# A change to a kernel

A Trainium2 kernel in raw Bass. Each change is traced through the code before it is run; then its result is given, and at the end why.

## The inputs

The reference program's inputs, by name, type and shape:

~~~text
x: float32 [2, 1024, 256]
ctx_1024: float32 [2, 77, 256]
g_xattn: float32 [1]
g_ffn: float32 [1]
L0_xattn_Wq: float32 [256, 256]
L0_xattn_bq: float32 [256]
L0_xattn_Wk: float32 [256, 256]
L0_xattn_bk: float32 [256]
L0_xattn_Wv: float32 [256, 256]
L0_xattn_bv: float32 [256]
L0_ffn_gamma: float32 [256]
L0_ffn_beta: float32 [256]
L0_ffn_router_w: float32 [8, 256]
L0_ffn_W1: float32 [8, 256, 1024]
L0_ffn_W2: float32 [8, 1024, 256]
~~~

## The kernel

This version passes the check below. Parts that the changes do not touch are left out, as marked.

~~~python
from contextlib import ExitStack
import concourse.bass as bass
from concourse import mybir
ALU = mybir.AluOpType
ACT = mybir.ActivationFunctionType
AX = mybir.AxisListType
F32, F16, BF16, I32 = mybir.dt.float32, mybir.dt.float16, mybir.dt.bfloat16, mybir.dt.int32
P = 128
B, S, D = 2, 1024, 256
C = 77
KD = D // P
NT = B * S // P
G = 4
NG = NT // G
E, H = 8, 1024
HC = H // P
CX = C + E
TOP = 2
PAIRS = TOP * NT
GAP = 3
TILES = max(GAP * k + min((TOP * B * S + (E - k) * (P - 1)) // P, (E - k) * B * S // P) for k in range(E))
EPS = 1e-5
TEMP = 1.5
BETA = 1.0 / D ** 0.5
FILL = [[0], [1], [2], [], [3]]
ROUTING_UPPER = [4, 5]
LATE_LOWER = [[4], [5], [], [6], [7], [], [8], [9], [], [10], [11], [], [12], [13], [], [14], [15]]
LATE_UPPER = [[n for n in ns if n not in ROUTING_UPPER] for ns in LATE_LOWER]
W_SCALE, X_SCALE, H_SCALE = 64.0, 16.0, 16.0
CHUNK = KD * H
NW = 2 * E
AHEAD = 3
PEELED = len(LATE_LOWER)
WARM = [20, 8, 4, 4, 8, 12, 4]
UNUSED = TOP * B * S
SURE = 37
BODY = 6
def gated_attention_moe(nc, x, ctx, g_x, g_f, wq, bq, wk, bk, wv, bv, gamma, beta, router, w1, w2, out):
    with ExitStack() as stack:
        def sb(name, shape, dt=F32):
            return stack.enter_context(nc.sbuf_tensor(name, shape, dt))
        def sem(name):
            return stack.enter_context(nc.semaphore(name))
        u_rows = nc.dram_tensor("u_rows", [B * S, D], F32, kind="Internal").ap()
        z_rows = nc.dram_tensor("z_rows", [B * S + GAP * P, D], F32, kind="Internal").ap()
        w_rows = nc.dram_tensor("w_rows", [UNUSED + GAP * P, 1], F32, kind="Internal").ap()
        ps = stack.enter_context(nc.psum_tensor("ps", [P, 8, 512], F32))
        w = sb("w", [P, AHEAD * CHUNK + NW * 2 * CHUNK], F16)
        w_hi, w_lo = w[:, 0:NW * 2 * CHUNK], w[:, AHEAD * CHUNK:]
        def raw(n):
            return w_lo[:, n * 2 * CHUNK:(n + 1) * 2 * CHUNK].bitcast(F32)
        def half(which, n):
            return which[:, n * 2 * CHUNK:n * 2 * CHUNK + CHUNK]
        never_loaded = w[:, CHUNK:2 * CHUNK].bitcast(F32)
        setup = sb("setup", [P, 3072])
        xs = sb("xs", [P, NT, D])
        arena = sb("arena", [P, 7168])
        def view(start, cols, dt=F32):
            return arena[:, start:start + cols].bitcast(dt) if dt != F32 else arena[:, start:start + cols]
        xT = view(1024, KD * 512).rearrange("p (k t) -> p k t", k=KD)
        ub = view(3072, 2 * G * D).rearrange("p (n i d) -> p n i d", n=2, i=G)
        pr = view(5120, 2 * G * C).rearrange("p (n i c) -> p n i c", n=2, i=G)
        pT = view(5760, 512)
        wq_sb = setup[:, 0:512].rearrange("p (k n) -> p k n", k=KD)
        wk_sb = setup[:, 512:1024].rearrange("p (k n) -> p k n", k=KD)
        wv_sb = setup[:, 1024:1536].rearrange("p (k n) -> p k n", k=KD)
        wqT = setup[:, 1536:2048].rearrange("p (m d) -> p m d", m=KD)
        xn = [ap.rearrange("p (i d) -> p i d", i=G) for ap in (view(0, G * D), setup[:, 0:G * D])]
        ctxT = setup[:, 2048:2048 + KD * B * C].rearrange("p (k c) -> p k c", k=KD)
        kT = setup[:, 2368:2368 + KD * B * C].rearrange("p (k c) -> p k c", k=KD)
        ctx_sb = never_loaded[:, 0:512].rearrange("p (b d) -> p b d", b=B)
        rows = never_loaded[:, 512:768]
        at_tile = view(0, PAIRS * TILES // 2, BF16).rearrange("p (k t a) -> p k t a", k=TOP, t=NT)
        coded = view(800, PAIRS * 2 * TILES // 2, BF16).rearrange("p (k t c a) -> p k t c a", k=TOP, t=NT, c=2)
        at_lane = view(2400, PAIRS * P // 2, BF16).rearrange("p (n b) -> p n b", n=PAIRS)
        tot = view(4448, E * NT).rearrange("p (e t) -> p e t", e=E)
        cum = view(4576, E * NT).rearrange("p (e t) -> p e t", e=E)
        pos = view(4704, NT * E).rearrange("p (t e) -> p t e", e=E)
        picked = view(4832, PAIRS * E).rearrange("p (k t e) -> p k t e", k=TOP, t=NT)
        ecmp = view(5088, TILES * E)[0:1].rearrange("p (a e) -> p a e", a=TILES)
        slot = view(5488, 3 * PAIRS).rearrange("p (n c) -> p n c", n=3)
        slot_i = view(5584, 3 * PAIRS, I32).rearrange("p (n c) -> p n c", n=3)
        code = view(5680, 2 * TILES).rearrange("p (n c) -> p n c", n=2)
        dstf = view(5780, 2 * TILES).rearrange("p (n c) -> p n c", n=2)
        etab_f = view(5880, TILES)[0:1]
        slot_i2 = view(5930, TILES, I32)
        tile_no = view(6800, TILES)
        unused_row = view(6850, -(-TILES // GAP) * GAP)
        latest_no = view(6904, -(-TILES // GAP) * GAP)
        zeros = view(7112, GAP)
        pair, src, dst = view(6960, TILES, I32), view(7010, TILES, I32), view(7060, TILES, I32)
        ug = view(0, 3 * D).rearrange("p (s d) -> p s d", s=3)
# ... lines 93 to 99 left out
        ident = sb("ident", [P, P])
        before = sb("before", [P, P], BF16)
        ones_b = sb("ones_b", [P, P], BF16)
        ones_f = sb("ones_f", [P, P])
        lane_no = sb("lane_no", [P, P], BF16)
        choice_lane = sb("choice_lane", [P, TOP])
        expert_no = sb("expert_no", [P, G, E])
# ... lines 107 to 123 left out
        def score_bank(g):
            return ps[:, 2 + 4 * (g % 2), 0:G * CX].rearrange("p (i c) -> p i c", i=G)
        lg_x = sb("lg_x", [P, 2, G, E])
        gb16 = sb("gb16", [P, KD, 2])
        stats = sb("stats", [P, G, 6])
        mv = sb("mv", [P, 2, 2, G, 2])
        var1 = sb("var1", [P, 2, G])
        rstd1 = sb("rstd1", [P, 2, G])
        var2 = sb("var2", [P, 2, NG, G])
        rstd2 = sb("rstd2", [P, 2, NG, G])
        less_mean = sb("less_mean", [P, NG, G])
        u_bias = sb("u_bias", [P, NG, G])
        res_scale = sb("res_scale", [P, 3, NG, G])
        x_bias = res_scale[:, 0, 0:2]
        small = sb("small", [P, 4, G])
        lg = sb("lg", [P, G, E])
        top = sb("top", [P, NT, E])
        top_no = sb("top_no", [P, NT, E], mybir.dt.uint32)
        sel = sb("sel", [P, TOP, NT, E])
        sel_sum = sb("sel_sum", [P, NT * E], BF16)
        edge = sb("edge", [P, E + 1])
        ecnt = sb("ecnt", [P, 4, E])
        ecnt_i = sb("ecnt_i", [P, 2, E], I32)
        slot_w = sb("slot_w", [P, 3])
        etab = sb("etab", [1, TILES + 1], I32)
        smx = sb("smx", [P, 2, NT])
        wts = sb("wts", [P, TOP, NT])
        x_in = [sem(f"x_in{g}") for g in range(NG)]
        rows_in, wq_in, wk_in, wv_in, vectors_in = (sem(n) for n in ("rows_in", "wq_in", "wk_in", "wv_in", "vectors_in"))
        x_biased = sem("x_biased")
        w_in = [sem(f"w_in{n}") for n in range(NW)]
        const_made, const_chain, edge_made, pad_written = (
            sem(n) for n in ("const_made", "const_chain", "edge_made", "pad_written"))
        w_hi_made, w_lo_made = sem("w_hi_made"), sem("w_lo_made")
        setup_pe, setup_copied, vectors_made = sem("setup_pe"), sem("setup_copied"), sem("vectors_made")
        ident_made, gates_made = sem("ident_made"), sem("gates_made")
        stats1, pow1, xn_made = sem("stats1"), sem("pow1"), sem("xn_made")
        x_turned, xT_made = sem("x_turned"), sem("xT_made")
        scored, centred, exped = sem("scored"), sem("centred"), sem("exped")
        p_turned, pT_made, attended = sem("p_turned"), sem("pT_made"), sem("attended")
        x2_made, stats2, pow_chain, pow2, pow3, u_made = (sem(n) for n in ("x2_made", "stats2", "pow_chain", "pow2", "pow3", "u_made"))
        warm_made, res_coded = sem("warm_made"), sem("res_coded")
        u_written = [sem(f"u_written{g}") for g in range(NG)]
        rg_summed, rg_centred, u_logits_read = sem("rg_summed"), sem("rg_centred"), sem("u_logits_read")
        logits_done, ranked = sem("logits_done"), sem("ranked")
        counted, coded_made, coded_out, index_made = (sem(n) for n in ("counted", "coded_made", "coded_out", "index_made"))
        res_made = sem("res_made")
        w_centred, w_exped = sem("w_centred"), sem("w_exped")
        at_tile_made, lanes_made, etab_made, codes_made = (
            sem(n) for n in ("at_tile_made", "lanes_made", "etab_made", "codes_made"))
        dve_step = sem("dve_step")
        gathered = [sem(f"gathered{s}") for s in range(3)]
        scattered = [sem(f"scattered{s}") for s in range(3)]
        uT_ready, xf_made, xh_made, x_ready = sem("uT_ready"), sem("xf_made"), sem("xh_made"), sem("x_ready")
        h_ready, silu_done = sem("h_ready"), sem("silu_done")
        hh_made, split_done = sem("hh_made"), sem("split_done")
        y_ready, y_out = sem("y_ready"), sem("y_out")
        z_written, weights_made, w_written, dst_made, all_added, out_written = (
            sem(n) for n in ("z_written", "weights_made", "w_written", "dst_made", "all_added", "out_written"))
        weighed = [sem(f"weighed{s}") for s in range(3)]
        w1_in = [sem(f"w1_in{b}") for b in range(2)]
        N_ROWS, N_VECTORS = 6, 3
        N_CONST = 11
        x_view = x.rearrange("b (p i) d -> b p i d", p=P)
        u_view = u_rows.rearrange("(p t) d -> p t d", p=P)
        def group(ap, g):
            return ap[g // 2, :, G * (g % 2):G * (g % 2) + G, :]
        def weight_source(n):
            e = n // 2
            if n % 2 == 0:
                return w1[e].rearrange("(k p) n -> p k n", p=P)
            return w2[e].rearrange("(c p) n -> p c n", p=P)
        def run_tiles(eng, engine, step, finish, more=None):
            for j in range(SURE):
                step(j, j % BODY, j // 3)
            eng.wait_ge(etab_made, 1)
            with eng.If(tiles_used(engine) > SURE):
                if more:
                    more()
                for j in range(SURE, TILES):
                    step(j, j % BODY, j // 3)
                finish(TILES)
            with eng.Else():
                finish(SURE)
        def tiles_used(engine):
            return nc.values_load(etab[0:1, TILES:TILES + 1], engines=(engine,), min_val=0, max_val=TILES,
                                  skip_runtime_bounds_check_because="a count of tiles, which the shapes bound")
        def late(which, j):
            return which[j] if isinstance(j, int) and j < PEELED else []
        block = stack.enter_context(nc.Block())
        @block.sync
        def _(sp):
            def load_x(g):
                sp.dma_start(xs[:, G * g:G * g + G, :], group(x_view, g)).then_inc(x_in[g], 16)
# ... lines 218 to 220 left out
            load_x(1)
            for g in range(2, NG):
                load_x(g)
            def load_weights(n):
                shape = "p (k n) -> p k n"
                sp.dma_start(raw(n).rearrange(shape, k=KD if n % 2 == 0 else HC), weight_source(n)).then_inc(w_in[n], 16)
# ... lines 227 to 234 left out
        def _(pool):
# ... lines 236 to 239 left out
            pool.memset(vectors[:], 0.0).then_inc(vectors_made, 1)
            pool.memset(ones_b[:], 1.0).then_inc(warm_made, 1)
            pool.wait_ge(vectors_made, 1)
            pool.dma_start(bv_sb[0:1], bv.unsqueeze(0)).then_inc(vectors_in, 16)
            pool.dma_start(g_sb[0:1, 0:1], g_x.unsqueeze(0)).then_inc(vectors_in, 16)
            pool.dma_start(g_sb[0:1, 1:2], g_f.unsqueeze(0)).then_inc(vectors_in, 16)
            pool.memset(expo[:], -0.5).then_inc(const_made, 1)
            pool.memset(ones_f[:], 1.0).then_inc(const_made, 1)
            pool.wait_ge(const_made, 1)
            def power_x(g):
                pool.wait_ge(stats1, g + 1)
                pool.tensor_tensor(rstd1[:, g % 2], var1[:, g % 2], expo[:], ALU.pow).then_inc(pow1, 1)
                if g >= 2:
                    pool.wait_ge(pow1, g + 1)
                    pool.tensor_tensor(x_bias[:, g % 2], x_bias[:, g % 2], rstd1[:, g % 2], ALU.mult).then_inc(x_biased, 1)
            def power_x2(g):
                pool.wait_ge(stats2, g + 1)
                pool.tensor_tensor(rstd2[:, 0, g], var2[:, 0, g], expo[:], ALU.pow).then_inc(pow_chain, 1)
                pool.wait_ge(pow_chain, g + 1)
                pool.tensor_tensor(u_bias[:, g], less_mean[:, g], rstd2[:, 0, g], ALU.mult).then_inc(pow2, 1)
                pool.tensor_tensor(rstd2[:, 1, g], var2[:, 1, g], expo[:], ALU.pow).then_inc(pow3, 1)
            power_x(0)
            power_x(1)
            pool.memset(edge[:, 0:1], 0.0).then_inc(edge_made, 1)
            pool.memset(zeros, 0.0).then_inc(edge_made, 1)
            pool.wait_ge(edge_made, 2)
            pool.dma_start(w_rows[UNUSED:UNUSED + GAP * P].rearrange("(p i) o -> p (i o)", p=P),
                           zeros).then_inc(pad_written, 16)
            pool.memset(before[:], 1.0).then_inc(const_chain, 1)
            pool.wait_ge(const_chain, 2)
            pool.affine_select(out=before[:], in_=before[:], compare_op=ALU.is_gt, fill=0.0, base=0,
                               pattern=[[1, P]], channel_multiplier=-1).then_inc(const_made, 1)
            def numbers(ap, pattern, base, channel):
                pool.iota(ap, pattern=pattern, base=base, channel_multiplier=channel,
                          allow_small_or_imprecise_dtypes=True).then_inc(const_made, 1)
            numbers(lane_no[:], [[1, P]], 0, 0)
            numbers(tile_no, [[1, TILES]], 0, 0)
            numbers(latest_no, [[1, -(-TILES // GAP)], [0, GAP]], 0, 0)
            numbers(first_no[:], [[GAP, E]], 0, 0)
            numbers(choice_lane[:], [[P, TOP]], 1, 1)
            numbers(ttile_no[:], [[1, NT]], 0, 0)
            numbers(expert_no[:], [[0, G], [1, E]], 0, 0)
            numbers(unused_row, [[0, -(-TILES // GAP)], [P, GAP]], UNUSED + NT, 1)
            for t in range(NG):
                if t + 2 < NG:
                    power_x(t + 2)
                power_x2(t)
            for k in range(TOP):
                pool.wait_ge(at_tile_made, k + 1)
                pool.tensor_tensor(coded[:, k, :, 1], at_tile[:, k],
                                   ttile_no[:].unsqueeze(2).to_broadcast([P, NT, TILES]), ALU.mult).then_inc(codes_made, 1)
            def gather(j):
                col = min(j, TILES - 1)
                pool.indirect_dma_start(out=ug[:, j % 3], out_offset=None, in_=u_rows,
                                        in_offset=bass.IndirectOffsetOnAxis(ap=src[:, col:col + 1], axis=0)
                                        ).then_inc(gathered[j % 3], 16)
            for g in range(NG):
                pool.wait_ge(u_written[g], 16)
            pool.wait_ge(index_made, 1)
            for j in range(3):
                gather(j)
            def weigh(j):
                pool.indirect_dma_start(out=slot_w[:, j % 3:j % 3 + 1], out_offset=None, in_=w_rows,
                                        in_offset=bass.IndirectOffsetOnAxis(ap=pair[:, j:j + 1], axis=0)
                                        ).then_inc(weighed[j % 3], 16)
# ... lines 305 to 312 left out
            def add_rows(j):
                pool.wait_ge(y_out, j + 1)
                for i in range(GAP) if j == GAP else range(j - 1, j) if j > GAP else ():
                    pool.wait_ge(scattered[i % 3], 16 * (i // 3 + 1))
                pool.indirect_dma_start(out=z_rows, out_offset=bass.IndirectOffsetOnAxis(ap=dst[:, j:j + 1], axis=0),
                                        in_=ys[:, j % 3], in_offset=None, compute_op=ALU.add).then_inc(scattered[j % 3], 16)
            def rows_of(j):
                pool.wait_ge(uT_ready, j - 2)
                gather(j)
# ... lines 322 to 340 left out
            with pool.Else():
                pool.wait_ge(scattered[(SURE - 1) % 3], 16 * ((SURE - 1) // 3 + 1))
                for j in range(SURE, SURE + 2):
                    pool.wait_ge(gathered[j % 3], 16 * (j // 3 + 1))
            pool.memset(edge[:, E:E + 1], 0.0).then_inc(all_added, 1)
        @block.scalar
        def _(act):
            def upper(n):
                act.wait_ge(w_in[n], 16)
                if n >= 2:
                    act.wait_ge(w_lo_made, n - 1)
                act.activation(half(w_hi, n), raw(n), ACT.Copy, scale=W_SCALE).then_inc(w_hi_made, 1)
            def copy(to, of):
                act.activation(to, of, ACT.Copy).then_inc(setup_copied, 1)
            def turned_x(g):
                act.wait_ge(x_turned, g + 1)
                for k in range(KD):
                    act.activation(xT[:, k], ps[:, k], ACT.Copy).then_inc(xT_made, 1)
            def load_rows(to, of):
                act.dma_start(to, of).then_inc(rows_in, 16)
# ... lines 361 to 370 left out
            for k in range(KD):
                act.activation(rg[:, k], cols[:, k, 4:12], ACT.Copy, scale=cols[:, k, 2:3]).then_inc(setup_copied, 1)
            act.wait_ge(setup_pe, 2)
            copy(wqT, ps[:, 4].rearrange("p (m d) -> p m d", m=KD))
            act.wait_ge(setup_pe, 3)
            for m in range(KD):
                act.activation(kT[:, m], ps[:, 5, m * B * C:(m + 1) * B * C], ACT.Identity,
                               bias=cols[:, m, 1:2]).then_inc(setup_copied, 1)
            turned_x(0)
            act.wait_ge(setup_pe, 4)
# ... lines 381 to 384 left out
            copy(r_bias[:], ps[:, 7, 200:208])
            act.activation(gb16[:], cols[:, :, 2:4], ACT.Copy, scale=X_SCALE).then_inc(setup_copied, 1)
            def norm_x(g):
                act.wait_ge(x_biased, g - 1)
                act.wait_ge(x_turned, g - 1)
                for i in range(G):
                    ins = act.activation(xn[g % 2][:, i], xs[:, G * g + i], ACT.Identity, bias=x_bias[:, g % 2, i:i + 1],
                                         scale=rstd1[:, g % 2, i:i + 1])
                ins.then_inc(xn_made, 1)
            def norm_u(g):
                act.wait_ge(pow2, g + 1)
                if g >= 2:
                    act.wait_ge(u_written[g - 2], 16)
                for i in range(G):
                    ins = act.activation(ub[:, g % 2, i], xs[:, G * g + i], ACT.Identity, bias=u_bias[:, g, i:i + 1],
                                         scale=rstd2[:, 0, g, i:i + 1])
                ins.then_inc(u_made, 1)
            def store_u(g):
                act.wait_ge(u_made, g + 1)
                act.dma_start(u_view[:, G * g:G * g + G, :], ub[:, g % 2]).then_inc(u_written[g], 16)
            def exponentials(g):
                act.wait_ge(centred, g + 1)
                for i in range(G):
                    ins = act.activation(pr[:, g % 2, i], score_bank(g)[:, i, 0:C], ACT.Exp, scale=BETA,
                                         bias=small[:, 0, i:i + 1], accum_out=den[:, g % 2, i:i + 1])
                ins.then_inc(exped, 1)
            exponentials(0)
# ... lines 412 to 415 left out
            copy(vT, ps[:, 4, 0:KD * B * C].rearrange("p (k b c) -> p k b c", k=KD, b=B))
            for t in range(NG):
                if t + 1 < NG:
                    turned_x(t + 1)
                if t == 0:
# ... lines 421 to 426 left out
                if t >= 1:
                    norm_u(t - 1)
                    store_u(t - 1)
                if t + 1 < NG:
                    exponentials(t + 1)
                if t + 2 < NG:
                    norm_x(t + 2)
            for n in FILL[NG]:
                upper(n)
            norm_u(NG - 1)
            store_u(NG - 1)
            act.wait_ge(res_coded, 1)
            for t in range(NT):
                act.activation(xs[:, t], xs[:, t], ACT.Identity, bias=res_scale[:, 2, t // G, t % G:t % G + 1],
                               scale=res_scale[:, 1, t // G, t % G:t % G + 1]).then_inc(res_made, 1)
            act.wait_ge(res_made, NT)
            act.dma_start(z_rows[0:B * S].rearrange("(p t) d -> p t d", p=P), xs[:]).then_inc(z_written, 16)
            act.dma_start(z_rows[B * S:B * S + GAP * P].rearrange("(p t) d -> p t d", p=P), xs[:, 0:GAP]).then_inc(z_written, 16)
            for k in range(TOP):
                act.wait_ge(at_tile_made, k + 1)
                act.activation(coded[:, k, :, 0], at_tile[:, k], ACT.Copy, scale=choice_lane[:, k:k + 1]).then_inc(lanes_made, 1)
            for n in ROUTING_UPPER:
                upper(n)
            act.wait_ge(w_centred, 1)
            act.activation(top[:], top[:], ACT.Exp, scale=1.0 / TEMP).then_inc(w_exped, 1)
            def place(j):
                return nc.values_load(etab[0:1, bass.ds(j, 1)] if not isinstance(j, int) else etab[0:1, j:j + 1],
                                      engines=(mybir.EngineType.Activation,), min_val=0, max_val=(E - 1) * 4 * CHUNK,
                                      skip_runtime_bounds_check_because="the table's entries are clamped to the experts")
            def fetch(j, b):
                if isinstance(j, int):
                    act.wait_ge(w_lo_made, 2 * min(j // GAP, E - 1) + 1)
                at = place(j)
                act.dma_start(w1_here[:, b, 0], w_hi[:, bass.ds(at, CHUNK)]).then_inc(w1_in[b], 16)
                act.dma_start(w1_here[:, b, 1], w_lo[:, bass.ds(at, CHUNK)]).then_inc(w1_in[b], 16)
            def step(j, phase, turn):
                s = phase % 3
                for half in range(2):
# ... lines 465 to 467 left out
                    act.activation(ps[:, 2 + half], ps[:, half], ACT.Silu,
                                   scale=1.0 / (W_SCALE * X_SCALE)).then_inc(silu_done, 1)
                for half in range(2):
                    act.wait_ge(silu_done, j * 2 + (half + 1))
                    if not isinstance(j, int) or j > 2:
                        act.wait_ge(y_ready, j - 2)
                    act.activation(hh[:, s, 512 * half:512 * half + 512], ps[:, 2 + half], ACT.Copy,
                                   scale=H_SCALE).then_inc(hh_made, 1)
                if GAP - 2 <= j < SURE - 2 or SURE <= j < TILES - 2:
                    fetch(j + 2, phase % 2)
                for n in late(LATE_UPPER, j + 1):
                    upper(n)
            act.activation(small[:, 0, 0:1], edge[:, 0:1], ACT.Silu)
            act.wait_ge(weights_made, 1)
            act.dma_start(w_rows[0:UNUSED].rearrange("(k p t) o -> p k (t o)", k=TOP, p=P), wts[:]).then_inc(w_written, 16)
            act.wait_ge(etab_made, 1)
            act.wait_ge(z_written, 32)
            def finish(n):
                pass
            def more():
                for j in (SURE, SURE + 1):
                    fetch(j, j % 2)
            run_tiles(act, mybir.EngineType.Activation, step, finish, more)
        @block.vector
        def _(dve):
            steps = [0]
            def link(ins):
                steps[0] += 1
                ins.then_inc(dve_step, 1)
                dve.wait_ge(dve_step, steps[0])
            def lower(n):
                dve.wait_ge(w_hi_made, n + 1)
                dve.scalar_tensor_tensor(out=half(w_lo, n), in0=raw(n), scalar=W_SCALE, in1=half(w_hi, n),
                                         op0=ALU.mult, op1=ALU.subtract).then_inc(w_lo_made, 1)
            def moments(g, which):
                for i in range(G):
                    ins = dve.bn_stats(stats[:, i], xs[:, G * g + i])
                link(ins)
                for i in range(G):
                    ins = dve.bn_aggr(mv[:, which, g % 2, i], stats[:, i])
                link(ins)
            def variance_x(g):
                dve.wait_ge(x_in[g], 16)
                moments(g, 0)
                dve.tensor_scalar(x_bias[:, g % 2], mv[:, 0, g % 2, :, 0], -1.0, None, ALU.mult)
                dve.tensor_scalar(var1[:, g % 2], mv[:, 0, g % 2, :, 1], EPS, None, ALU.add).then_inc(stats1, 1)
            def spread_x(g):
                dve.wait_ge(pow1, g + 1)
                link(dve.tensor_tensor(sd1[:, g % 2], var1[:, g % 2], rstd1[:, g % 2], ALU.mult))
            def norm_x(g):
                if g == 1:
                    dve.wait_ge(setup_pe, 3)
                dve.wait_ge(pow1, g + 1)
                for i in range(G):
                    ins = dve.tensor_scalar(xn[g % 2][:, i], xs[:, G * g + i], mv[:, 0, g % 2, i, 0:1],
                                            rstd1[:, g % 2, i:i + 1], ALU.subtract, ALU.mult)
                ins.then_inc(xn_made, 1)
            def centre(g):
                dve.wait_ge(scored, g + 1)
                scores = score_bank(g)
                if g >= 2:
                    spread_x(g)
                link(dve.tensor_reduce(small[:, 1], scores[:, :, 0:C], AX.X, ALU.max))
                link(dve.tensor_tensor(lg_x[:, g % 2], scores[:, :, C:CX], sd1[:, g % 2].unsqueeze(2).to_broadcast([P, G, E]),
                                       ALU.mult))
                dve.tensor_scalar(small[:, 0], small[:, 1], -BETA, None, ALU.mult).then_inc(centred, 1)
            def attend(g):
                dve.wait_ge(exped, g + 1)
# ... lines 536 to 549 left out
                dve.tensor_scalar(less_mean[:, g], mean, -1.0, None, ALU.mult)
                dve.tensor_scalar(var2[:, 1, g], var, EPS, None, ALU.add).then_inc(stats2, 1)
                dve.wait_ge(logits_done, g + 1)
                dve.tensor_tensor(lg[:], ps[:, 7, 0:G * E].rearrange("p (i e) -> p i e", i=G),
                                  small[:, 3].unsqueeze(2).to_broadcast([P, G, E]), ALU.mult).then_inc(u_logits_read, 1)
            def logits(g):
                dve.wait_ge(u_logits_read, g + 1)
                link(dve.tensor_tensor(lg[:], lg[:], lg_x[:, g % 2], ALU.add))
                dve.wait_ge(pow2, g + 1)
                link(dve.tensor_tensor(lg[:], lg[:], rstd2[:, 0, g].unsqueeze(2).to_broadcast([P, G, E]), ALU.mult))
                link(dve.tensor_tensor(lg[:], lg[:], r_bias[:].unsqueeze(1).to_broadcast([P, G, E]), ALU.add))
            def choose(g):
# ... lines 562 to 568 left out
                for k in range(TOP):
                    ins = dve.tensor_tensor(sel[:, k, own], expert_no[:],
                                            top_no[:, own, k:k + 1].to_broadcast([P, G, E]), ALU.is_equal)
                link(ins)
                dve.tensor_tensor(sel_sum[:, G * E * g:G * E * (g + 1)].rearrange("p (i e) -> p i e", i=G),
                                  sel[:, 0, own], sel[:, 1, own], ALU.add).then_inc(ranked, 1)
            variance_x(0)
            variance_x(1)
# ... lines 577 to 581 left out
            for b in range(B):
                ins = dve.scalar_tensor_tensor(out=gk[:, :, b, C:CX], in0=ps[:, 2, 0:E].unsqueeze(1).to_broadcast([P, KD, E]),
                                               scalar=-1.0 / D, in1=rg[:], op0=ALU.mult, op1=ALU.add)
            ins.then_inc(rg_centred, 1)
            variance_x(2)
            centre(0)
            for t in range(NG):
                if t == 1:
                    variance_x(3)
# ... lines 591 to 593 left out
                if t >= 1:
                    logits(t - 1)
                    choose(t - 1)
                if t + 1 < NG:
                    centre(t + 1)
                attend(t)
            dve.wait_ge(pow3, NG)
            link(dve.tensor_scalar(res_scale[:, 0], rstd2[:, 1], tg[:, 1:2], None, ALU.mult))
            dve.tensor_scalar(res_scale[:, 1], res_scale[:, 0], 1.0, None, ALU.add)
            dve.tensor_tensor(res_scale[:, 2], res_scale[:, 0], less_mean[:], ALU.mult).then_inc(res_coded, 1)
            for n in FILL[NG]:
                lower(n)
            logits(NG - 1)
            choose(NG - 1)
            for g in (NG - 2, NG - 1):
                dve.wait_ge(u_written[g], 16)
            dve.wait_ge(counted, 1)
            link(dve.tensor_copy(tot, ps[:, 7, NT * E:2 * NT * E].rearrange("p (t e) -> p e t", e=E)))
            flat = "p e t -> p (e t)"
            link(dve.tensor_tensor_scan(cum.rearrange(flat), ones_f[:], tot.rearrange(flat), 0.0, ALU.mult, ALU.add))
            link(dve.tensor_copy(edge[:, 1:E + 1], cum[:, :, NT - 1]))
            link(dve.tensor_tensor(ecnt[:, 0], edge[:, 1:E + 1], edge[:, 0:E], ALU.subtract))
            link(dve.tensor_scalar(ecnt_i[:, 0], ecnt[:, 0], float(P - 1), None, ALU.add))
            link(dve.tensor_scalar(ecnt_i[:, 1], ecnt_i[:, 0], 7, None, ALU.arith_shift_right))
            link(dve.tensor_copy(ecnt[:, 1], ecnt_i[:, 1]))
            link(dve.tensor_tensor_scan(ecnt[:, 2], first_no[:], ecnt[:, 1], 0.0, ALU.max, ALU.add))
            link(dve.tensor_tensor(ecnt[:, 3], ecnt[:, 2], ecnt[:, 1], ALU.subtract))
            link(dve.scalar_tensor_tensor(out=ecnt[:, 3], in0=ecnt[:, 3], scalar=float(P), in1=edge[:, 0:E],
                                          op0=ALU.mult, op1=ALU.subtract))
            link(dve.tensor_tensor(cum, cum, tot, ALU.subtract))
            link(dve.tensor_tensor(cum, cum, ecnt[:, 3].unsqueeze(2).to_broadcast([P, E, NT]), ALU.add))
            link(dve.tensor_tensor(pos, ps[:, 7, 0:NT * E].rearrange("p (t e) -> p t e", e=E),
                                   cum.rearrange("p e t -> p t e"), ALU.add))
            for k in range(TOP):
                ins = dve.tensor_tensor(picked[:, k], sel[:, k], pos, ALU.mult)
            link(ins)
            link(dve.tensor_reduce(slot[:, 0], picked.rearrange("p k t e -> p (k t) e"), AX.X, ALU.add))
            link(dve.tensor_copy(slot_i[:, 0], slot[:, 0]))
            dve.tensor_scalar(slot_i[:, 1], slot_i[:, 0], 7, None, ALU.arith_shift_right)
            link(dve.tensor_scalar(slot_i[:, 2], slot_i[:, 0], P - 1, None, ALU.bitwise_and))
            link(dve.tensor_copy(slot[:, 1:3], slot_i[:, 1:3]))
            tile_of = slot[:, 1].rearrange("p (k t) -> p k t", k=TOP)
            for k in range(TOP):
                ins = dve.tensor_tensor(at_tile[:, k], tile_no.unsqueeze(1).to_broadcast([P, NT, TILES]),
                                        tile_of[:, k].unsqueeze(2).to_broadcast([P, NT, TILES]), ALU.is_equal)
                ins.then_inc(at_tile_made, 1)
            for n in range(PAIRS):
                ins = dve.tensor_scalar(at_lane[:, n], lane_no[:], slot[:, 2, n:n + 1], None, ALU.is_equal)
                if n % 8 == 7:
                    ins.then_inc(coded_made, 1)
            dve.wait_ge(coded_out, 1)
            link(dve.tensor_copy(code.rearrange("p c a -> p (c a)"), ps[:, 7, 256:256 + 2 * TILES]))
            dve.scalar_tensor_tensor(out=dstf[:, 0], in0=code[:, 0], scalar=0.0, in1=unused_row[:, 0:TILES], op0=ALU.is_equal, op1=ALU.mult)
            link(dve.scalar_tensor_tensor(out=dstf[:, 1], in0=code[:, 0], scalar=float(NT), in1=code[:, 1],
                                          op0=ALU.mult, op1=ALU.add))
            link(dve.scalar_tensor_tensor(out=pair, in0=dstf[:, 1], scalar=float(-NT), in1=dstf[:, 0],
                                          op0=ALU.add, op1=ALU.add))
            dve.tensor_scalar(src, pair, B * S - 1, None, ALU.bitwise_and).then_inc(index_made, 1)
            link(dve.tensor_scalar(slot_i2, pair, 12, 11, ALU.arith_shift_right, ALU.arith_shift_left))
            dve.wait_ge(index_made, 1)
            dve.tensor_tensor(dst, src, slot_i2, ALU.add).then_inc(dst_made, 1)
            dve.tensor_tensor(ecmp, tile_no[0:1].unsqueeze(2).to_broadcast([1, TILES, E]),
                              ecnt[0:1, 2].unsqueeze(1).to_broadcast([1, TILES, E]), ALU.is_ge).then_inc(dve_step, 1)
            steps[0] += 1
            dve.wait_ge(dve_step, steps[0])
            link(dve.tensor_reduce(etab_f, ecmp, AX.X, ALU.add))
            dve.tensor_copy(etab[:, TILES:TILES + 1], ecnt[0:1, 2, E - 1:E])
            link(dve.scalar_tensor_tensor(out=etab_f, in0=etab_f, scalar=float(E - 1), in1=latest_no[0:1, 0:TILES],
                                          op0=ALU.min, op1=ALU.min))
            dve.tensor_scalar(etab[:, 0:TILES], etab_f, float(4 * CHUNK), None, ALU.mult).then_inc(etab_made, 1)
            link(dve.tensor_copy(smx[:, 0], top[:, :, 0]))
            dve.tensor_tensor(top[:], top[:], smx[:, 0].unsqueeze(2).to_broadcast([P, NT, E]), ALU.subtract).then_inc(w_centred, 1)
            dve.wait_ge(w_exped, 1)
            link(dve.tensor_reduce(smx[:, 1], top[:], AX.X, ALU.add))
            link(dve.reciprocal(smx[:, 0], smx[:, 1]))
            link(dve.tensor_scalar(smx[:, 1], smx[:, 0], tg[:, 1:2], 1.0 / (W_SCALE * H_SCALE), ALU.mult, ALU.mult))
            for k in range(TOP):
                ins = dve.tensor_tensor(wts[:, k], top[:, :, k], smx[:, 1], ALU.mult)
            ins.then_inc(weights_made, 1)
            def prepare(j, s):
                dve.wait_ge(uT_ready, j + 1)
                for k in range(KD):
                    ins = dve.tensor_scalar(xf[:, k], ps[:, 6, k * P:(k + 1) * P], gb16[:, k, 0:1], gb16[:, k, 1:2],
                                            ALU.mult, ALU.add)
                ins.then_inc(xf_made, 1)
                dve.wait_ge(xf_made, j + 1)
                dve.tensor_copy(xh[:, s], xf).then_inc(xh_made, 1)
                dve.wait_ge(xh_made, j + 1)
                dve.tensor_tensor(xl[:, s], xf, xh[:, s], ALU.subtract).then_inc(x_ready, 1)
            def evacuate(j, s, turn):
                dve.wait_ge(y_ready, j + 1)
                if not isinstance(turn, int) or turn > 0:
                    dve.wait_ge(scattered[s], turn * 16)
                dve.wait_ge(weighed[s], turn * 16 + 16)
                dve.tensor_scalar(ys[:, s], ps[:, 7, 0:D], slot_w[:, s:s + 1], None, ALU.mult).then_inc(y_out, 1)
            def lower_hidden(j, s):
                for half in range(2):
                    part = slice(512 * half, 512 * half + 512)
                    dve.wait_ge(hh_made, j * 2 + (half + 1))
                    dve.scalar_tensor_tensor(out=hl[:, s, part], in0=ps[:, 2 + half], scalar=H_SCALE, in1=hh[:, s, part],
                                             op0=ALU.mult, op1=ALU.subtract).then_inc(split_done, 1)
            def step(j, phase, turn):
                s = phase % 3
                if not isinstance(j, int) or j > 1:
                    evacuate(j - 2, (s + 1) % 3, turn - (s < 2))
                prepare(j + 1, (s + 1) % 3)
                for n in late(LATE_LOWER, j)[:1]:
                    lower(n)
                lower_hidden(j, s)
                for n in late(LATE_LOWER, j)[1:]:
                    lower(n)
            prepare(0, 0)
            def finish(n):
                evacuate(n - 2, (n - 2) % 3, (n - 2) // 3)
                evacuate(n - 1, (n - 1) % 3, (n - 1) // 3)
            run_tiles(dve, mybir.EngineType.DVE, step, finish)
        @block.tensor
        def _(pe):
            def keep_warm(times, bank):
                for _ in range(times):
                    pe.matmul(ps[:, bank].rearrange("p (n q) -> p n q", n=4), ones_b[:],
                              ones_b[:].unsqueeze(1).to_broadcast([P, 4, P]), start=True, stop=True)
# ... lines 716 to 743 left out
            def turn_x(g):
                pe.wait_ge(xn_made, g + 1)
                for i in range(G):
                    for k in range(KD):
                        ins = pe.transpose(ps[:, k, i * P:(i + 1) * P], xn[g % 2][:, i, k * P:(k + 1) * P], ident[:])
                ins.then_inc(x_turned, 1)
# ... lines 750 to 762 left out
            def turn_p(g):
                pe.wait_ge(exped, g + 1)
                for i in range(G):
                    ins = pe.transpose(ps[0:C, 3, i * P:(i + 1) * P], pr[:, g % 2, i], ident[:])
                ins.then_inc(p_turned, 1)
            def attend(g):
                pe.wait_ge(pT_made, g + 1)
                if g >= 1:
                    pe.wait_ge(x2_made, g)
                for i in range(G):
                    ins = pe.matmul(ps[:, 4 + i // 2, D * (i % 2):D * (i % 2) + D], pT[0:C, i * P:(i + 1) * P],
                                    v_sb[0:C, (g // 2) * D:(g // 2 + 1) * D], start=True, stop=True)
                ins.then_inc(attended, 1)
            def turn_v():
                for k in range(KD):
                    for b in range(B):
                        n = (k * B + b) * C
                        ins = pe.transpose(ps[:, 4, n:n + C], v_sb[0:C, b * D + k * P:b * D + (k + 1) * P], ident[0:C, 0:C])
                ins.then_inc(setup_pe, 1)
            def route_v():
                pe.wait_ge(setup_copied, 14)
                for b in range(B):
                    for k in range(KD):
                        ins = pe.matmul(ps[0:C, 7, 320 + b * E:320 + (b + 1) * E], vT[:, k, b], rgc[:, k],
                                        start=(k == 0), stop=(k == KD - 1))
                ins.then_inc(setup_pe, 1)
            def route(g):
                if g >= 1:
                    pe.wait_ge(u_logits_read, g)
                for i in range(G):
                    ins = pe.matmul(ps[:, 7, i * E:(i + 1) * E], pT[0:C, i * P:(i + 1) * P], vr[0:C, g // 2], start=True, stop=True)
                ins.then_inc(logits_done, 1)
            keep_warm(WARM[1], 0)
# ... lines 796 to 801 left out
            for m in range(KD):
                pe.matmul(ps[:, 7, 200:200 + E], cols[:, m, 3:4].to_broadcast([P, P]), cols[:, m, 4:12],
                          start=(m == 0), stop=(m == KD - 1))
            for m in range(KD):
# ... lines 806 to 812 left out
            for b in range(B):
                for k in range(KD):
                    pe.matmul(ps[0:C, 3, b * D:(b + 1) * D], ctxT[:, k, b * C:(b + 1) * C], wv_sb[:, k],
                              start=(k == 0), stop=False)
                pe.matmul(ps[0:C, 3, b * D:(b + 1) * D], ones_f[:, 0:C], bv_sb, start=False, stop=True)
            pe.matmul(ps[:, 5, 400:402], ones_f[:], g_sb, start=True, stop=True).then_inc(setup_pe, 1)
            pe.wait_ge(setup_copied, 13)
            pe.wait_ge(gates_made, 1)
            turn_v()
            for t in range(NG):
                if t + 1 < NG:
                    keep_warm(WARM[2], 0)
                    turn_x(t + 1)
                if t == 0:
                    route_v()
                turn_p(t)
                if t + 1 < NG:
                    score(t + 1)
                attend(t)
                if t == 0:
                    pe.wait_ge(setup_copied, 15)
                route(t)
            keep_warm(WARM[4], 0)
            pe.wait_ge(ranked, NG)
            pe.matmul(ps[:, 7, 0:NT * E], before[:], sel_sum[:], start=True, stop=True)
            pe.matmul(ps[:, 7, NT * E:2 * NT * E], ones_b[:], sel_sum[:], start=True, stop=True).then_inc(counted, 1)
            for n in range(PAIRS):
                if n % 8 == 0:
                    pe.wait_ge(coded_made, n // 8 + 1)
                if n % NT == 0:
                    pe.wait_ge(codes_made, n // NT + 1)
                    pe.wait_ge(lanes_made, n // NT + 1)
                ins = pe.matmul(ps[:, 7, 256:256 + 2 * TILES], at_lane[:, n],
                                coded[:, n // NT, n % NT].rearrange("p c a -> p (c a)"),
                                start=(n == 0), stop=(n == PAIRS - 1))
            ins.then_inc(coded_out, 1)
            def turn_rows(j, s, turn):
                pe.wait_ge(gathered[s], (turn + 1) * 16)
                if not isinstance(j, int) or j > 0:
                    pe.wait_ge(x_ready, j)
                for k in range(KD):
                    ins = pe.transpose(ps[:, 6, k * P:(k + 1) * P], ug[:, s, k * P:(k + 1) * P], ident[:])
                ins.then_inc(uT_ready, 1)
            def hidden(j, s, b):
# ... lines 857 to 862 left out
                for c in range(HC):
# ... lines 864 to 866 left out
                    for k in range(KD):
                        part = slice(k * H + c * P, k * H + (c + 1) * P)
                        pe.matmul(o, hi[:, part], xh[:, s, k], start=(k == 0), stop=False)
                        pe.matmul(o, hi[:, part], xl[:, s, k], start=False, stop=False)
                        ins = pe.matmul(o, lo[:, part], xh[:, s, k], start=False, stop=(k == KD - 1))
                    if c % 4 == 3:
                        ins.then_inc(h_ready, 1)
            def back(j, s, at):
                pe.wait_ge(split_done, j * 2 + 2)
                if j_of(j) is not None:
                    pe.wait_ge(w_lo_made, 2 * min(j // GAP, E - 1) + 2)
                if not isinstance(j, int) or j > 0:
                    pe.wait_ge(y_out, j)
                o = ps[:, 7, 0:D]
                for c in range(HC):
                    part = bass.ds(at + (2 * CHUNK + c * D), D)
                    hi, lo = hh[:, s, c * P:(c + 1) * P], hl[:, s, c * P:(c + 1) * P]
                    pe.matmul(o, hi, w_hi[:, part], start=(c == 0), stop=False)
                    pe.matmul(o, hi, w_lo[:, part], start=False, stop=False)
                    ins = pe.matmul(o, lo, w_hi[:, part], start=False, stop=(c == HC - 1))
                ins.then_inc(y_ready, 1)
            def j_of(j):
                return j if isinstance(j, int) else None
            def place(j):
                return nc.values_load(etab[0:1, bass.ds(j, 1)] if not isinstance(j, int) else etab[0:1, j:j + 1],
                                      engines=(mybir.EngineType.PE,), min_val=0, max_val=(E - 1) * 4 * CHUNK,
                                      skip_runtime_bounds_check_because="the table's entries are clamped to the experts")
            known = {}
            def step(j, phase, turn):
                s = phase % 3
                turn_rows(j + 1, (s + 1) % 3, turn + (s == 2))
                at = place(j)
                hidden(j, s, phase % 2)
                if j_of(j) != 0:
                    back(j - 1, (s + 2) % 3, known["last"])
                known["last"] = at
# ... lines 903 to 906 left out
            def finish(n):
                back(n - 1, (n - 1) % 3, place(n - 1))
            run_tiles(pe, mybir.EngineType.PE, step, finish)
_INS = ["x", "ctx_1024", "g_xattn", "g_ffn", "L0_xattn_Wq", "L0_xattn_bq", "L0_xattn_Wk", "L0_xattn_bk",
        "L0_xattn_Wv", "L0_xattn_bv", "L0_ffn_gamma", "L0_ffn_beta", "L0_ffn_router_w", "L0_ffn_W1", "L0_ffn_W2"]
def kernel(**inputs):
# ... lines 913 to 918 left out
    for name in _INS:
        a = _np.ascontiguousarray(inputs[name])
        arrays[f"in_{name}"] = a
        args.append(nc.dram_tensor(f"in_{name}", a.shape, _mybir.dt.from_np(a.dtype), kind="ExternalInput").ap())
    out = nc.dram_tensor("out_0", (B, S, D), F32, kind="ExternalOutput").ap()
# ... lines 924 to 927 left out
~~~

## The check

Each version is built for the chip and then run in the instruction-level simulator with its race detector on. The run must end, and the outputs must be finite and agree with the reference within bounds. A version can fail by a data race, a semaphore race, a deadlock, NaN or inf, wrong values, a read of memory that it has not written, or a refusal by the build. The simulator fills memory that was never written with NaN and refuses most reads of bytes that still belong to an earlier tile.

## Change 1, to the kernel above

~~~diff
--- before.py
+++ after.py
@@ -18,6 +18,7 @@
 TOP = 2
 PAIRS = TOP * NT
 GAP = 3
+ACT_LANES = 8
 TILES = max(GAP * k + min((TOP * B * S + (E - k) * (P - 1)) // P, (E - k) * B * S // P) for k in range(E))
 EPS = 1e-5
 TEMP = 1.5
@@ -73,8 +74,7 @@
         at_tile = view(0, PAIRS * TILES // 2, BF16).rearrange("p (k t a) -> p k t a", k=TOP, t=NT)
         coded = view(800, PAIRS * 2 * TILES // 2, BF16).rearrange("p (k t c a) -> p k t c a", k=TOP, t=NT, c=2)
         at_lane = view(2400, PAIRS * P // 2, BF16).rearrange("p (n b) -> p n b", n=PAIRS)
-        tot = view(4448, E * NT).rearrange("p (e t) -> p e t", e=E)
-        cum = view(4576, E * NT).rearrange("p (e t) -> p e t", e=E)
+        lane_off = view(6100, ACT_LANES * P // 2, BF16).rearrange("p (n b) -> p n b", n=ACT_LANES)
         pos = view(4704, NT * E).rearrange("p (t e) -> p t e", e=E)
         picked = view(4832, PAIRS * E).rearrange("p (k t e) -> p k t e", k=TOP, t=NT)
         ecmp = view(5088, TILES * E)[0:1].rearrange("p (a e) -> p a e", a=TILES)
@@ -140,6 +140,7 @@
         top = sb("top", [P, NT, E])
         top_no = sb("top_no", [P, NT, E], mybir.dt.uint32)
         sel = sb("sel", [P, TOP, NT, E])
+        none = sb("none", [P, E], BF16)
         sel_sum = sb("sel_sum", [P, NT * E], BF16)
         edge = sb("edge", [P, E + 1])
         ecnt = sb("ecnt", [P, 4, E])
@@ -169,6 +170,8 @@
         counted, coded_made, coded_out, index_made = (sem(n) for n in ("counted", "coded_made", "coded_out", "index_made"))
         res_made = sem("res_made")
         w_centred, w_exped = sem("w_centred"), sem("w_exped")
+        none_made = sem("none_made")
+        lanes_off, act_lanes = sem("lanes_off"), sem("act_lanes")
         at_tile_made, lanes_made, etab_made, codes_made = (
             sem(n) for n in ("at_tile_made", "lanes_made", "etab_made", "codes_made"))
         dve_step = sem("dve_step")
@@ -261,6 +264,7 @@
             power_x(0)
             power_x(1)
             pool.memset(edge[:, 0:1], 0.0).then_inc(edge_made, 1)
+            pool.memset(none[:], 0.0).then_inc(none_made, 1)
             pool.memset(zeros, 0.0).then_inc(edge_made, 1)
             pool.wait_ge(edge_made, 2)
             pool.dma_start(w_rows[UNUSED:UNUSED + GAP * P].rearrange("(p i) o -> p (i o)", p=P),
@@ -445,6 +449,12 @@
             for k in range(TOP):
                 act.wait_ge(at_tile_made, k + 1)
                 act.activation(coded[:, k, :, 0], at_tile[:, k], ACT.Copy, scale=choice_lane[:, k:k + 1]).then_inc(lanes_made, 1)
+            for n in range(PAIRS - ACT_LANES, PAIRS):
+                act.activation(lane_off[:, n - PAIRS + ACT_LANES], lane_no[:], ACT.Abs, scale=-1.0,
+                               bias=slot[:, 2, n:n + 1]).then_inc(lanes_off, 1)
+            act.wait_ge(lanes_off, ACT_LANES)
+            act.activation(at_lane[:, PAIRS - ACT_LANES:PAIRS], lane_off, ACT.Relu, scale=-1.0,
+                           bias=ones_f[:, 0:1]).then_inc(act_lanes, 1)
             for n in ROUTING_UPPER:
                 upper(n)
             act.wait_ge(w_centred, 1)
@@ -608,22 +618,14 @@
             for g in (NG - 2, NG - 1):
                 dve.wait_ge(u_written[g], 16)
             dve.wait_ge(counted, 1)
-            link(dve.tensor_copy(tot, ps[:, 7, NT * E:2 * NT * E].rearrange("p (t e) -> p e t", e=E)))
-            flat = "p e t -> p (e t)"
-            link(dve.tensor_tensor_scan(cum.rearrange(flat), ones_f[:], tot.rearrange(flat), 0.0, ALU.mult, ALU.add))
-            link(dve.tensor_copy(edge[:, 1:E + 1], cum[:, :, NT - 1]))
-            link(dve.tensor_tensor(ecnt[:, 0], edge[:, 1:E + 1], edge[:, 0:E], ALU.subtract))
-            link(dve.tensor_scalar(ecnt_i[:, 0], ecnt[:, 0], float(P - 1), None, ALU.add))
+            link(dve.tensor_scalar(ecnt_i[:, 0], ps[:, 1, NT * E:NT * E + E], float(P - 1), None, ALU.add))
             link(dve.tensor_scalar(ecnt_i[:, 1], ecnt_i[:, 0], 7, None, ALU.arith_shift_right))
             link(dve.tensor_copy(ecnt[:, 1], ecnt_i[:, 1]))
             link(dve.tensor_tensor_scan(ecnt[:, 2], first_no[:], ecnt[:, 1], 0.0, ALU.max, ALU.add))
             link(dve.tensor_tensor(ecnt[:, 3], ecnt[:, 2], ecnt[:, 1], ALU.subtract))
-            link(dve.scalar_tensor_tensor(out=ecnt[:, 3], in0=ecnt[:, 3], scalar=float(P), in1=edge[:, 0:E],
-                                          op0=ALU.mult, op1=ALU.subtract))
-            link(dve.tensor_tensor(cum, cum, tot, ALU.subtract))
-            link(dve.tensor_tensor(cum, cum, ecnt[:, 3].unsqueeze(2).to_broadcast([P, E, NT]), ALU.add))
-            link(dve.tensor_tensor(pos, ps[:, 7, 0:NT * E].rearrange("p (t e) -> p t e", e=E),
-                                   cum.rearrange("p e t -> p t e"), ALU.add))
+            link(dve.scalar_tensor_tensor(out=pos, in0=ecnt[:, 3].unsqueeze(1).to_broadcast([P, NT, E]), scalar=float(P),
+                                          in1=ps[:, 1, 0:NT * E].rearrange("p (t e) -> p t e", e=E),
+                                          op0=ALU.mult, op1=ALU.add))
             for k in range(TOP):
                 ins = dve.tensor_tensor(picked[:, k], sel[:, k], pos, ALU.mult)
             link(ins)
@@ -637,7 +639,7 @@
                 ins = dve.tensor_tensor(at_tile[:, k], tile_no.unsqueeze(1).to_broadcast([P, NT, TILES]),
                                         tile_of[:, k].unsqueeze(2).to_broadcast([P, NT, TILES]), ALU.is_equal)
                 ins.then_inc(at_tile_made, 1)
-            for n in range(PAIRS):
+            for n in range(PAIRS - ACT_LANES):
                 ins = dve.tensor_scalar(at_lane[:, n], lane_no[:], slot[:, 2, n:n + 1], None, ALU.is_equal)
                 if n % 8 == 7:
                     ins.then_inc(coded_made, 1)
@@ -833,11 +835,30 @@
                     pe.wait_ge(setup_copied, 15)
                 route(t)
             keep_warm(WARM[4], 0)
+            def count(t):
+                later = NT - t
+                ins = pe.matmul(ps[:, 1, (t + 1) * E:(NT + 1) * E].rearrange("p (t e) -> p t e", e=E), ones_b[:],
+                                sel_sum[:, t * E:(t + 1) * E].unsqueeze(1).to_broadcast([P, later, E]),
+                                start=False, stop=(t == NT - 1))
+                return ins
+            def rank(t, n):
+                pe.matmul(ps[:, 1, t * E:(t + n) * E], before[:], sel_sum[:, t * E:(t + n) * E], start=False, stop=False)
+            pe.wait_ge(ranked, NG - 1)
+            pe.wait_ge(none_made, 1)
+            pe.matmul(ps[:, 1, 0:(NT + 1) * E].rearrange("p (t e) -> p t e", e=E), ones_b[:],
+                      none[:].unsqueeze(1).to_broadcast([P, NT + 1, E]), start=True, stop=False)
+            rank(0, G * (NG - 1))
+            for t in range(G * (NG - 1)):
+                count(t)
             pe.wait_ge(ranked, NG)
-            pe.matmul(ps[:, 7, 0:NT * E], before[:], sel_sum[:], start=True, stop=True)
-            pe.matmul(ps[:, 7, NT * E:2 * NT * E], ones_b[:], sel_sum[:], start=True, stop=True).then_inc(counted, 1)
+            rank(G * (NG - 1), G)
+            for t in range(G * (NG - 1), NT):
+                ins = count(t)
+            ins.then_inc(counted, 1)
             for n in range(PAIRS):
-                if n % 8 == 0:
+                if n == PAIRS - ACT_LANES:
+                    pe.wait_ge(act_lanes, 1)
+                elif n % 8 == 0:
                     pe.wait_ge(coded_made, n // 8 + 1)
                 if n % NT == 0:
                     pe.wait_ge(codes_made, n // NT + 1)
~~~

### Trace

**Step 1. Hunks in order.**
- `ACT_LANES = 8` is new.
- The arena views `tot` and `cum` go; `lane_off` comes at column 6100.
- `none`, an SBUF tile [P, 8] in BF16, is new.
- Semaphores `none_made`, `lanes_off` and `act_lanes` are new.
- Pool zeroes `none` between two `edge_made` memsets.
- ACT builds the last 8 `at_lane` rows through Abs and Relu.
- DVE loses the scan over tiles and reads counts and ranks from PSUM bank 1.
- The DVE `at_lane` loop runs to 24.
- PE accumulates ranks and prefix counts in bank 1 instead of bank 7, part of them after `ranked` 3. The coding loop waits on `act_lanes` at n = 24.

**Step 2. Constants.** In TILES, k=5 gives 15+34=49, k=6 gives 18+min(33,32)=50 and k=7 gives 21+16=37. So TILES = 50, NT = 16, PAIRS = 32, NG = 4.

**Step 3. Does `lane_off` overlap something live?** It spans 6100 to 6612 (8·128/2 = 512 columns). `slot_i2` ends at 5980 and `tile_no` begins at 6800. `pT` spans 5760 to 6272, so 6100 to 6272 is shared. The last readers of `pT` are PE's `attend(3)` and `route(3)`, issued before the matmul carrying `counted`. The Trainium skill's TensorE page states that matmuls start and complete in program order. DVE does `dve.wait_ge(counted, 1)` before any `at_tile_made`, and ACT waits for `at_tile_made` 2 before the first Abs. That orders the overwrite.
The views in the omitted lines 93 to 99 may lie there too. Expert-phase writers such as `prepare(0, 0)` need gathers, which need `index_made`, then `coded_out`, then `act_lanes`, incremented by the reader of `lane_off`. Attention-phase operands of PE close as `pT` does. A persistent constant there cannot be excluded from the printed lines.

**Step 4. ACT's writes into `at_lane`.** Rows 24 to 31 occupy columns 2400+24·64 = 3936 to 4448, inside the old `ub`. Is the store of `ub` finished? DVE still waits on `u_written[2]` and `u_written[3]` just before `counted`, and ACT follows through `at_tile_made`. DVE writes rows 0 to 23 only, so the bytes are disjoint.

**Step 5. ACT's reads.** `slot[:, 2]` is written by `link(dve.tensor_copy(slot[:, 1:3], ...))`, completed before the `at_tile` instructions. `lane_no` is a `const_made` product; the eleven are `expo`, `ones_f`, `before` and eight iotas, matching N_CONST. The wait on them in DVE is in unseen lines, but `at_tile` itself reads `tile_no`, a later iota than `lane_no`, all from Pool. `ones_f` is earlier still; Pool waits on `const_made` just after it. The Abs results reach Relu across `act.wait_ge(lanes_off, ACT_LANES)`: eight increments, value 8, only ACT increments.

**Step 6. Values of the ACT lanes.** Abs gives |slot − lane|, an integer up to 127, exact in BF16. Relu(1 − that) is 1 on equality and 0 otherwise, the same as `is_equal`. Shapes are [P, 8, 128] on both sides. The biases are [P, 1] F32, legal pointer operands. Both are cheap functions that the skill's ScalarE page lists as fillers in every set.

**Step 7. Coding loop counts.** DVE increments `coded_made` at n = 7, 15, 23: value 3. PE waits for 1 at n=0, 2 at n=8, 3 at n=16; at n=24 the branch takes `act_lanes` 1. `codes_made` and `lanes_made` are awaited at n=0 and n=16, unchanged. No wait asks for a fourth increment.

**Step 8. Is there a cycle through ACT?** ACT's lanes need only `at_tile_made` 2, which DVE gives before waiting on `coded_out`. Before that ACT waits on `res_coded` and `res_made`, both earlier. The new ACT code precedes `w_centred`, which DVE reaches after `coded_out`. For PE, `ranked` 3 comes from `choose(2)` at DVE's t=3; `ranked` 4 needs `logits_done` 4 from `route(3)`, issued before the new waits. `none_made` comes from Pool early. No cycle.

**Step 9. Who else is in bank 1?** `turn_x(3)` writes banks 0 and 1 and ACT's `turned_x(3)` reads them. PE's new start matmul comes after `ranked` 3. `score(3)`, partly hidden, consumes `xT`, and `scored` 4 gates DVE's `centre(3)`, then exponentials, `turn_p(3)` and `attend(3)`, all before the new matmuls on PE. The data flow therefore puts the reads of bank 1 behind. In the window after it, DVE's `attend(3)` works from other banks and bank 7; its printed tail reads `ps[:, 7`. `keep_warm(WARM[4], 0)` uses bank 0.
Afterward DVE reads bank 1 after `counted`, while PE's next matmul writes bank 7 and is held by `coded_made`. `hidden(0)` reuses bank 1 only after `coded_out`. No conflict is met.

**Step 10. Accumulation.** The first matmul, `start=True`, writes zeros on columns 0:136 across 128 partitions, clearing the bank's bits and setting those columns. All later ones have `start=False` and add. `rank(0, 12)` covers 0:96 and `rank(12, 4)` covers 96:128. `count(0)` writes 8:136 with later = 16, 128 columns. `count(11)` writes 96:136, later = 5. `count(15)` writes 128:136, later = 1. Shapes agree. Column group t gets its rank plus the counts of all earlier tiles; group 16 gets the totals. Only `count(15)` has stop, on part of the range; the PSUM page states `last_mm` has no observable effect.

**Step 11. Partial `sel_sum`.** Before `ranked` 4, PE reads columns 0:96. `choose(3)` writes 96:128 only. Disjoint. `before` is older in Pool than the `expert_no` that `choose` reads.

**Step 12. DVE arithmetic.** The old `pos` was rank + inclusive prefix − tile count + (128·start − edge), the edge removing earlier experts. The new prefix is already per expert and exclusive, so 128·`ecnt[:, 3]` + bank 1 is equal. `ecnt_i[:, 0]` takes total + 127. Each new instruction has one PSUM input. Every step is linked. `ecnt[:, 0]` and `edge[:, 1:]` have no printed reader left; `edge[:, 0:1]` is still memset for ACT's Silu. In Pool, `edge_made` still reaches 2 from `edge` and `zeros`.

**Step 13. Space.** `none` itself is 16 bytes a partition, and three semaphores are new; a total cannot be formed.

**Step 14. Weighing.** No fault follows from the printed lines. The riskiest new access is ACT's write of `lane_off` over the old `pT`, closed by `dve.wait_ge(counted, 1)` ahead of `at_tile_made`. Remaining doubt lies in the hidden arena views and in the treatment of a group stopped on part of its columns. A pass is expected.

Verdict before the run: it passes the check (chance of passing: 86 in 100).

### Result

The version passed the check.

## Why change 1 passed

A near version failed with a data race:

~~~text
PsumBankConflict: PSUM bank conflict (core 0): DVE READ(ps) and the earlier PE WRITE(ps) both use PSUM bank 7, partitions 0-31, and nothing orders them: the earlier instruction is PE instruction #221 and engine DVE is only synchronized with PE instructions through #207.
Prior Instruction I-3779 :  PE Matmult out=[dt.float32@ps_set+3616:[[4096, 128], [1, 104]]] in=[dt.bfloat16@sel_sum_set+24:[[128, 128], [0, 13], [1, 8]], dt.bfloat16@ones_b_set:[[128, 128], [1, 128]]] start_tensor_calc=False stop_tensor_calc=False tile_size=(128, 128) tile_position=(0, 0) 
[cut]
~~~

From that version to this one:

~~~diff
--- before.py
+++ after.py
@@ -619,5 +619,5 @@
                 dve.wait_ge(u_written[g], 16)
             dve.wait_ge(counted, 1)
-            link(dve.tensor_scalar(ecnt_i[:, 0], ps[:, 7, NT * E:NT * E + E], float(P - 1), None, ALU.add))
+            link(dve.tensor_scalar(ecnt_i[:, 0], ps[:, 1, NT * E:NT * E + E], float(P - 1), None, ALU.add))
             link(dve.tensor_scalar(ecnt_i[:, 1], ecnt_i[:, 0], 7, None, ALU.arith_shift_right))
             link(dve.tensor_copy(ecnt[:, 1], ecnt_i[:, 1]))
@@ -625,5 +625,5 @@
             link(dve.tensor_tensor(ecnt[:, 3], ecnt[:, 2], ecnt[:, 1], ALU.subtract))
             link(dve.scalar_tensor_tensor(out=pos, in0=ecnt[:, 3].unsqueeze(1).to_broadcast([P, NT, E]), scalar=float(P),
-                                          in1=ps[:, 7, 0:NT * E].rearrange("p (t e) -> p t e", e=E),
+                                          in1=ps[:, 1, 0:NT * E].rearrange("p (t e) -> p t e", e=E),
                                           op0=ALU.mult, op1=ALU.add))
             for k in range(TOP):
@@ -838,13 +838,13 @@
             def count(t):
                 later = NT - t
-                ins = pe.matmul(ps[:, 7, (t + 1) * E:(NT + 1) * E].rearrange("p (t e) -> p t e", e=E), ones_b[:],
+                ins = pe.matmul(ps[:, 1, (t + 1) * E:(NT + 1) * E].rearrange("p (t e) -> p t e", e=E), ones_b[:],
                                 sel_sum[:, t * E:(t + 1) * E].unsqueeze(1).to_broadcast([P, later, E]),
                                 start=False, stop=(t == NT - 1))
                 return ins
             def rank(t, n):
-                pe.matmul(ps[:, 7, t * E:(t + n) * E], before[:], sel_sum[:, t * E:(t + n) * E], start=False, stop=False)
+                pe.matmul(ps[:, 1, t * E:(t + n) * E], before[:], sel_sum[:, t * E:(t + n) * E], start=False, stop=False)
             pe.wait_ge(ranked, NG - 1)
             pe.wait_ge(none_made, 1)
-            pe.matmul(ps[:, 7, 0:(NT + 1) * E].rearrange("p (t e) -> p t e", e=E), ones_b[:],
+            pe.matmul(ps[:, 1, 0:(NT + 1) * E].rearrange("p (t e) -> p t e", e=E), ones_b[:],
                       none[:].unsqueeze(1).to_broadcast([P, NT + 1, E]), start=True, stop=False)
             rank(0, G * (NG - 1))
~~~

The early counting is safe because it has a bank of its own. After `pe.wait_ge(ranked, NG - 1)` PE may run ahead of DVE's handling of group 3, whose logits DVE still takes from bank 7 with `dve.tensor_tensor(lg[:], ps[:, 7, 0:G * E]...)` after `logits_done` 4. In the passing version `rank` and `count` write `ps[:, 1, ...]`. Bank 1's earlier contents were consumed through `xT` before `score(3)`, whose body is left out.

The near version kept bank 7. Its write at offset 3616 is 7·512 + 32, 104 columns wide, with `sel_sum` at 24: `count(3)`. Instruction #207 fits the last matmul of `route(3)`: 8 warming matmuls, the start matmul, one `rank` and four `count` make 14, and 207 + 14 = 221. The DVE read is therefore likely the `lg` read; the message does not name it. The start matmul also zeroes columns 0:136, so the logits could be lost.

The original kernel wrote its ranks and counts into bank 7 only after `pe.wait_ge(ranked, NG)`, which `choose(3)` gives after that read. The deciding rule is in the message and in the Trainium skill's PSUM page: order two engines by bank and quadrant, not by address. A chip outcome is not run.

The trace in hindsight. The forecast was right. Step 9 decided it: it put the earlier reads of bank 1 before the new matmuls and noted that DVE's `attend(3)` uses bank 7. One remark in step 9 is false: it calls `score(3)` partly hidden, but no line of its body is printed. The recounts of TILES = 50, the `coded_made` value 3, the column ranges of `count` and the eleven constants agree with the code.

Step 14 ranked `lane_off` as the riskiest access; the near run shows that the bank of the early matmuls was at least as delicate. Step 9 rested on the hidden `score` and on DVE's partly hidden `attend`, steps 3 and 13 on hidden views and an unformed total. The pass settles these for the simulator: no overlap was reported, space sufficed, and a group stopped on part of its columns was accepted.

To carry over. When a wait is lowered so that PE may start a matmul group earlier, list every read or write of that PSUM bank and quadrant by another engine that the old wait covered, whatever the columns, and check that the new wait or something else orders it, or take a different bank.
